# A change to a kernel

A Trainium2 kernel in raw Bass. Each change is traced through the code before it is run; then its result is given, and at the end why.

## The reference

~~~python
import numpy as np
import jax
import jax.numpy as jnp
def _softmax(x, axis=-1):
    return jax.nn.softmax(x, axis=axis)
def _gelu(x):
    return jax.nn.gelu(x, approximate=True)
def _silu(x):
    return jax.nn.silu(x)
def _sigmoid(x):
    return jax.nn.sigmoid(x)
def _layernorm(x, axis=-1, eps=1e-05):
    m = jnp.mean(x, axis=axis, keepdims=True)
    v = jnp.var(x, axis=axis, keepdims=True)
    return (x - m) / jnp.sqrt(v + eps)
def _scatter_add(tgt, idx, src, axis=0):
    return tgt.at[idx].add(src)
def _segment_sum(src, seg, n):
    return jax.ops.segment_sum(src, seg, n)
kernel_name = 'mk_adj_preln_d1_adj_r2_a7ce50'
def setup_inputs(seed: int=0):
    np.random.seed(seed)
    _w = jnp.asarray
    def _rec_inputs():
        import jax
        import jax.numpy as jnp
        _gk = jax.random.key(seed)
        x = -0.0005207 + 1.001 * jax.random.normal(jax.random.fold_in(_gk, 1), (8192, 128), jnp.float32)
        _w = (1.0 + jnp.arange(8192, dtype=jnp.float32)) ** (-0.5)
        _w = _w / _w.mean()
        _pij = jnp.clip(0.000488281 * _w[:, None] * _w[None, :], 0.0, 1.0)
        _a = jax.random.uniform(jax.random.fold_in(_gk, 2), (8192, 8192)) < _pij
        _a = jnp.logical_or(_a, jnp.eye(8192, dtype=bool))
        _af = _a.astype(jnp.float32)
        _af = _af * jax.random.uniform(jax.random.fold_in(_gk, 3), (8192, 8192), jnp.float32, 0.05, 1)
        adj = _af
        return (x, adj)
    x, adj = _rec_inputs()
    def _L0_gnn_setup():
        import jax, jax.numpy as jnp
        import numpy as np
        N = 4096
        D_IN = 128
        D_OUT = 128
        key = jax.random.key(seed)
        k1, k2, k3 = jax.random.split(key, 3)
        x = jax.random.normal(k1, (N, D_IN), dtype=jnp.float32)
        adj = jax.random.uniform(k2, (N, N), dtype=jnp.float32)
        W = jax.random.normal(k3, (D_OUT, D_IN), dtype=jnp.float32) * (1.0 / np.sqrt(D_IN))
        return {'x': x, 'adj': adj, 'W': W}
    _L0_gnn_all = _L0_gnn_setup()
    _L0_gnn_in = {k: v for k, v in _L0_gnn_all.items() if k in ('W',)}
    del _L0_gnn_all
    return {'x': x, 'adj': adj, 'L0_gnn_W': _L0_gnn_in['W']}
def reference(x, adj, L0_gnn_W):
    import jax
    import jax.numpy as jnp
    def _L0_gnn_ref(x, adj, W):
        import jax, jax.numpy as jnp
        import numpy as np
        N = 4096
        D_IN = 128
        D_OUT = 128
        A_hat = adj + jnp.eye(adj.shape[0], dtype=adj.dtype)
        d_inv_sqrt = jnp.sum(A_hat, axis=1) ** (-0.5)
        A_norm = d_inv_sqrt[:, None] * A_hat * d_inv_sqrt[None, :]
        support = x @ W.T
        out = A_norm @ support
        return jax.nn.relu(out)
    h = jnp.maximum(_layernorm(x, axis=-1), 0.0)
    x = x + _L0_gnn_ref(h, adj, L0_gnn_W)
    return x
_drawn_inputs = setup_inputs
def setup_inputs(seed=0):
    import zlib
    import numpy as np
    out = dict(_drawn_inputs(seed))
    spreads = {}
    factors = {}
    for name, (base, spread) in spreads.items():
        noise = np.random.default_rng([zlib.crc32(name.encode()), seed]).standard_normal(out[name].shape)
        drawn = base * np.exp(spread * noise) if base else spread * noise
        out[name] = jnp.asarray(drawn.astype(out[name].dtype))
    for name, factor in factors.items():
        out[name] = (out[name] * factor).astype(out[name].dtype)
    return out
~~~

## The kernel

This version passes the check below. Lines that stand in the diff are not repeated here, as marked.

~~~python
import concourse.bass as bass
from concourse import mybir
from contextlib import ExitStack
F32 = mybir.dt.float32
ALU = mybir.AluOpType
ACT = mybir.ActivationFunctionType
AXX = mybir.AxisListType.X
P = 128
# ... lines 9 to 24 stand in the diff
        self.block, self.summed = kind != "far", kind != "again"
        self.chunk = 0
class Plan:
    def __init__(self, G):
        self.G = G
        last_kept = [min(g + BANDS[g], G - 1) for g in range(G)]
        near_left = [list(range(last_kept[g] + 1)) for g in range(G)]
        again_left = [list(range(last_kept[g] + 1, G)) for g in range(G)]
        self.far_chunks = []
        far_left = []
        for g in range(G):
            wide = (G - 1 - last_kept[g])
            cuts = [c * wide // (-(-wide // SUB)) for c in range(-(-wide // SUB) + 1)] if wide else [0]
            self.far_chunks.append(len(cuts) - 1)
            row = []
            for a in range(SUB):
                for k in range(len(cuts) - 1):
                    r = Load("far", g, last_kept[g] + 1 + cuts[k], a, (cuts[k + 1] - cuts[k]) * B)
                    r.chunk = k
                    row.append(r)
            far_left.append(row)
        far_unsummed = [len(row) for row in far_left]
        unsummed = [0] * G
        rows_left = [G] * G
        self.loads, self.blocks, self.sessions, self.slots, self.parked_rows = [], [], [], [], []
        events, later = [], []
        ready = [None] * G
        begun = [False] * G
        slot_busy = [None] * SLOTS
        slot_free_at = [0.0] * SLOTS
        flight, to_add, to_sum, waiting, units = [], [], [], [], []
        act_jobs, dve_jobs, pe_jobs, pool_jobs = [], [], [], []
        holder = {}
# ... lines 58 to 69 stand in the diff
            later.append((at, n, what))
        def summed(n, at):
            i = self.loads[n].strip
            unsummed[i] -= 1
            if not (unsummed[i] or near_left[i]):
                pe_jobs.append((at + US_LAG, US_MIX, "mix", i))
        def end_session(i, at):
            s = holder.pop(i)
            if not rows_left[i]:
                s["how"] = "gather"
                dve_jobs.append((at, 0.7, "gather", s["no"]))
            elif i in parked:
                s["how"] = "merge"
                dve_jobs.append((at, 0.7, "merge", s["no"]))
            else:
                s["how"] = "park"
                parked.add(i)
                self.parked_rows.append(i)
                act_jobs.append((at, 0.6, "park", s["no"]))
        def may(what, arg):
            if what == "gather":
                return total_free <= t
            if what == "project":
                return aux_free <= t
            if what == "mix":
# ... lines 95 to 101 stand in the diff
                    return jobs.pop(k)
            return None
        while len(self.blocks) < G * G or dve_jobs or act_jobs or pe_jobs or pool_jobs or holder:
            t += step
            assert t < 3000
            for x in [x for x in later if x[0] <= t]:
                later.remove(x)
                k = self.slots[x[1]]
                slot_busy[k].discard(x[2])
                if not slot_busy[k]:
                    slot_busy[k] = None
                    slot_free_at[k] = t
            for x in [x for x in flight if x[0] <= t]:
                flight.remove(x)
                n = x[1]
                r = self.loads[n]
                if r.kind == "first":
                    to_add.append(n)
                if r.kind == "far":
                    to_sum.append(n)
                elif r.strip != r.column:
                    waiting.append((n, t + 0.1))
            if len(hidden_at) < min(g + 1, G) and (not hidden_at or hidden_at[-1] and hidden_at[-1] <= t):
                put(t, "x", len(hidden_at))
                dve_jobs.append((t + 8, 2.4, "normalise", len(hidden_at)))
                hidden_at.append(None)
# ... lines 128 to 135 stand in the diff
                if run in choice:
# ... lines 137 to 157 stand in the diff
                    self.slots.append(slot)
                    put(t, "fetch", n)
                    dma = max(dma, t - step) + US_MB * r.columns / (4 * B if r.kind == "far" else B)
                    slot_busy[slot] = {k for k, on in (("multiply", r.block), ("sum", r.summed)) if on}
                    self.loads.append(r)
                    if r.kind == "first":
                        unsummed[r.strip] += 1
                    flight.append((dma + US_LAND, n))
            if pool <= t:
                job = pick(pool_jobs)
                if job:
                    _, took, what, arg = job
                    put(t, what, arg)
                    pool = max(pool, t - step) + took
                    if what == "eye":
                        waiting.append((arg, pool + 0.1))
                    elif what == "scale":
                        act_jobs.append((pool + US_LAG, US_HIDDEN, "hidden", arg))
            if dve <= t:
                job = pick(dve_jobs)
                if job:
                    _, took, what, arg = job
                    put(t, what, arg)
                    dve = max(dve, t - step) + took
# ... lines 182 to 189 stand in the diff
                        normal_at[arg] = dve + 1.5
                    elif what == "merge" or what == "gather":
                        s = self.sessions[arg]
                        bank_free.append((dve, s["bank"], s))
                        if what == "gather":
                            total_free = float("inf")
                            gathered.append((dve, s["row"]))
                            pe_jobs.append((dve + 0.8, 1.6, "project", s["row"]))
                elif to_add:
                    n = to_add.pop(0)
                    r = self.loads[n]
                    put(t, "reduce", n)
                    start = max(dve, t - step)
                    dve = start + US_FIRST + (US_ADD if begun[r.strip] else 0.0)
                    begun[r.strip] = True
                    release(n, "sum", start + 1.3)
                    summed(n, dve)
                    if r.strip == r.column:
                        pool_jobs.append((start + 1.4, US_EYE, "eye", n))
            if act <= t:
                job = pick(act_jobs)
                if job:
                    _, took, what, arg = job
                    put(t, what, arg)
                    act = max(act, t - step) + took
                    if what == "park":
                        s = self.sessions[arg]
# ... lines 217 to 223 stand in the diff
                    n = to_sum.pop(0)
                    r = self.loads[n]
                    put(t, "sum", n)
                    act = max(act, t - step) + 0.3 + r.columns / 1200
                    release(n, "sum", act)
                    far_unsummed[r.strip] -= 1
                    if not far_unsummed[r.strip]:
                        dve_jobs.append((act + US_LAG, 0.5, "far", r.strip))
            units += [x for x in waiting if ready[self.loads[x[0]].column] is not None
                      and max(ready[self.loads[x[0]].column], x[1]) <= t]
            waiting = [x for x in waiting if x not in units]
            if pe <= t:
                job = pick(pe_jobs)
                open_bank = [b for b in bank_free if b[0] <= t]
                able = [x for x in units if self.loads[x[0]].strip in holder] if not open_bank else units
                if job:
                    _, took, what, arg = job
                    put(t, what, arg)
# ... lines 242 to 250 stand in the diff
                elif able:
                    x = able[0]
                    units.remove(x)
                    n = x[0]
                    i = self.loads[n].strip
                    if i not in holder:
                        open_bank.sort(key=lambda b: b[0])
                        bank_free.remove(open_bank[0])
                        s = dict(no=len(self.sessions), row=i, bank=open_bank[0][1], former=open_bank[0][2],
                                 begin=len(self.blocks))
                        self.sessions.append(s)
                        holder[i] = s
                    s = holder[i]
                    s["end"] = len(self.blocks)
                    put(t, "block", len(self.blocks))
                    self.blocks.append((n, s))
                    pe = max(pe, t - step) + US_BLOCK
                    release(n, "multiply", pe)
                    rows_left[i] -= 1
                    if not rows_left[i]:
                        end_session(i, pe + 0.2)
            for i in list(holder):
                idle = not any(self.loads[x[0]].strip == i for x in units)
                soon = any(self.loads[x[0]].strip == i and ready[self.loads[x[0]].column] is not None for x in waiting)
                soon = soon or any(self.loads[n].strip == i and self.loads[n].block
                                   and ready[self.loads[n].column] is not None for _, n in flight)
                if len(holder) == NACC and idle and not soon and i < G - 1 and not any(b[0] <= t + 4 for b in bank_free):
                    end_session(i, max(t, pe) + 0.2)
        self.x_after = [0, 0] + [k + 1 for k, (_, row) in enumerate(gathered) if row in parked]
        assert len(self.x_after) >= G
        for k, (_, row) in enumerate(gathered):
            after = self.x_after[k]
            put(gathered[after - 1][0] if after else max(ready), "again_x", row)
        self.timeline = [what for _, _, what in sorted(events)]
        self.us = t
def gcn_kernel(nc, x, adj, adj_t, wT, out):
    G = x.shape[0]
    D = P
    EPS = 1e-5
    plan = Plan(G)
    loads, blocks, timeline = plan.loads, plan.blocks, plan.timeline
    adj_rows = adj.rearrange("(g a p) e -> g a p e", a=SUB, p=P)
    ctx = ExitStack()
    with ctx:
        def sb(name, shape, dt=F32):
            return ctx.enter_context(nc.sbuf_tensor(name, shape, dt))
        def pb(name):
            return ctx.enter_context(nc.psum_tensor(name, [P, B], F32))
        def sem(name):
            return ctx.enter_context(nc.semaphore(name))
        parks = [e[1] for e in timeline if e[0] == "park"]
        merges = [e[1] for e in timeline if e[0] == "merge"]
        gathers = [e[1] for e in timeline if e[0] == "gather"]
        row_of = [s["row"] for s in plan.sessions]
        parked_rows = plan.parked_rows
# ... lines 306 to 312 stand in the diff
        factor = sb("factor", [P, G, SUB])
        minus_half = sb("minus_half", [P, SUB])
        ones = sb("ones", [P, 1])
# ... lines 316 to 322 stand in the diff
        minus_mean = sb("minus_mean", [P, SUB])
        rstd = sb("rstd", [P, SUB])
# ... lines 325 to 331 stand in the diff
        aux = pb("aux")
        landed = [sem(f"landed{k}") for k in range(SLOTS)]
        w_in = sem("w_in")
# ... lines 335 to 340 stand in the diff
        multiplied = sem("multiplied")
        far_summed = sem("far_summed")
        halved = sem("halved")
        folded = sem("folded")
        row_added = sem("row_added")
        far_reduced = sem("far_reduced")
        far_total_ready = sem("far_total_ready")
        mixed = sem("mixed")
        degree_ready = sem("degree_ready")
        factor_ready = sem("factor_ready")
        scale_ready = sem("scale_ready")
        parked_ready = sem("parked_ready")
        merged_ready = sem("merged_ready")
        stats_ready = sem("stats_ready")
        moments_ready = sem("moments_ready")
        var_ready = sem("var_ready")
        rstd_ready = sem("rstd_ready")
# ... lines 358 to 363 stand in the diff
        slots = plan.slots
        uses, former = [], []
        for n, k in enumerate(slots):
            uses.append(slots[:n].count(k))
            former.append(max((m for m in range(n) if slots[m] == k), default=None))
        far_no, half_no, block_no, eye_no = {}, {}, {}, {}
        row_adds = [0] * G
        added = 0
        for e in timeline:
            if e[0] == "sum":
                far_no[e[1]] = len(far_no) + 1
            elif e[0] == "reduce":
                half_no[e[1]] = len(half_no) + 1
                added += 1
                row_adds[loads[e[1]].strip] = added
            elif e[0] == "eye":
                eye_no[e[1]] = len(eye_no) + 1
            elif e[0] == "block":
                block_no[blocks[e[1]][0]] = e[1] + 1
        def there(eng, n):
            eng.wait_ge(landed[slots[n]], 16 * (uses[n] + 1))
        def slot_free(eng, n):
            m = former[n]
            if m in far_no:
                eng.wait_ge(far_summed, far_no[m])
            if m in half_no:
                eng.wait_ge(halved, half_no[m])
            if m in block_no:
                eng.wait_ge(multiplied, block_no[m])
        def row_sums(g):
            return S[:, g].rearrange("p t d -> p (t d)")
        def parked_there(eng, k):
            row = row_of[k]
            eng.wait_ge(parked_ready, parked_rows.index(row) + 1)
# ... lines 398 to 403 stand in the diff
            for e in timeline:
                if e[0] == "fetch":
                    n = e[1]
                    r = loads[n]
                    if former[n] is not None:
                        slot_free(sp, n)
                    to = slot[slots[n]][:].rearrange("p t i -> p (t i)")
                    if r.block:
                        sp.dma_start(to, adj_t[r.strip, r.column]).then_inc(landed[slots[n]], 16)
                    else:
# ... lines 414 to 419 stand in the diff
            nc.gpsimd.memset(ident[:], 0.0).then_inc(consts_ready, 1)
            nc.gpsimd.memset(minus_half[:], -0.5).then_inc(consts_ready, 1)
            nc.gpsimd.memset(ones[:], 1.0).then_inc(consts_ready, 1)
            pool.wait_ge(consts_ready, 3)
            nc.gpsimd.affine_select(out=ident[:], in_=ident[:], compare_op=ALU.not_equal, fill=1.0, base=0,
                                    pattern=[[-1, P]], channel_multiplier=1).then_inc(ident_ready, 1)
            pool.wait_ge(ident_ready, 1)
            again = stores = 0
            for e in timeline:
                if e[0] == "eye":
                    n = e[1]
                    pool.wait_ge(halved, half_no[n])
                    for t in range(SUB):
                        own = slot[slots[n]][:, t, t * P:(t + 1) * P]
                        last = nc.gpsimd.tensor_tensor(out=own, in0=own, in1=ident[:], op=ALU.add)
# ... lines 435 to 452 stand in the diff
                    pool.wait_ge(var_ready, g + 1)
                    if g >= 1:
                        pool.wait_ge(scale_ready, g)
                    nc.gpsimd.tensor_tensor(out=rstd[:], in0=variance[:], in1=minus_half[:],
                                            op=ALU.pow).then_inc(rstd_ready, 1)
                    pool.wait_ge(rstd_ready, g + 1)
                    nc.gpsimd.tensor_tensor(out=shift[:], in0=minus_mean[:], in1=rstd[:],
                                            op=ALU.mult).then_inc(shift_ready, 1)
                elif e[0] == "scale":
                    g = e[1]
                    pool.wait_ge(degree_ready, g + 1)
                    nc.gpsimd.tensor_tensor(out=factor[:, g, :], in0=degree[:], in1=minus_half[:],
                                            op=ALU.pow).then_inc(factor_ready, 1)
# ... lines 466 to 476 stand in the diff
            for e in timeline:
                if e[0] == "sum":
                    n = e[1]
                    r = loads[n]
                    there(act, n)
                    if r.strip >= 2:
                        act.wait_ge(far_total_ready, r.strip - 1)
                    piece = slot[slots[n]][:].rearrange("p t i -> p (t i)")[:, 0:r.columns]
                    nc.scalar.activation(piece, piece, ACT.Copy,
                                         accum_out=far_sums[:, r.strip % 2, r.part, r.chunk:r.chunk + 1]).then_inc(
                        far_summed, 1)
                elif e[0] == "park":
                    s = plan.sessions[e[1]]
                    act.wait_ge(multiplied, s["end"] + 1)
                    nc.scalar.copy(parked[:, parked_rows.index(s["row"]), :],
                                   acc[s["bank"]][:]).then_inc(parked_ready, 1)
                elif e[0] == "hidden":
# ... lines 494 to 539 stand in the diff
                    dve.wait_ge(x_in, 16 * (g + 1))
                    for s in range(SUB):
                        last = nc.vector.bn_stats(stats[:, s, :], xg[:, s, :])
                    last.then_inc(stats_ready, 1)
                    dve.wait_ge(stats_ready, g + 1)
                    for s in range(SUB):
                        last = nc.vector.bn_aggr(moments[:, s, :], stats[:, s, :])
                    last.then_inc(moments_ready, 1)
                    dve.wait_ge(moments_ready, g + 1)
                    if g >= 1:
                        dve.wait_ge(shift_ready, g)
                    nc.vector.tensor_scalar(minus_mean[:], moments[:, :, 0], -1.0, None, ALU.mult)
                    nc.vector.tensor_scalar(variance[:], moments[:, :, 1], EPS, None, ALU.add).then_inc(var_ready, 1)
                elif e[0] == "far":
                    g = e[1]
                    chunks = plan.far_chunks[g]
                    if g >= 2:
                        dve.wait_ge(degree_ready, g - 1)
                    if chunks:
                        dve.wait_ge(far_summed, max(far_no[n] for n in far_no if loads[n].strip == g))
                        nc.vector.tensor_reduce(far_total[:, g % 2], far_sums[:, g % 2, :, 0:chunks], AXX,
                                                ALU.add).then_inc(far_reduced, 1)
                        far_folds += 1
                        dve.wait_ge(far_reduced, far_folds)
                        nc.vector.tensor_scalar(far_total[:, g % 2], far_total[:, g % 2], 1.0, None,
                                                ALU.add).then_inc(far_total_ready, 1)
                    else:
                        nc.vector.memset(far_total[:, g % 2], 1.0).then_inc(far_total_ready, 1)
                elif e[0] == "degree":
                    g = e[1]
                    dve.wait_ge(mixed, g + 1)
                    dve.wait_ge(far_total_ready, g + 1)
                    if g >= 1:
                        dve.wait_ge(factor_ready, g)
# ... lines 574 to 583 stand in the diff
                    dve.wait_ge(multiplied, s["end"] + 1)
                    parked_there(dve, e[1])
                    home = parked[:, parked_rows.index(s["row"]), :]
                    nc.vector.tensor_tensor(out=home, in0=acc[s["bank"]][:], in1=home,
                                            op=ALU.add).then_inc(merged_ready, 1)
# ... lines 589 to 603 stand in the diff
            fins = 0
            for e in timeline:
                if e[0] == "block":
                    k = e[1]
                    n, s = blocks[k]
                    r = loads[n]
                    if k == s["begin"] and s["former"]:
                        former_session = s["former"]
                        if former_session["how"] == "park":
                            pe.wait_ge(parked_ready, parks.index(former_session["no"]) + 1)
                        elif former_session["how"] == "merge":
# ... lines 615 to 625 stand in the diff
                elif e[0] == "mix":
                    g = e[1]
                    pe.wait_ge(row_added, row_adds[g])
                    if g == 0:
                        pe.wait_ge(consts_ready, 3)
                    else:
                        pe.wait_ge(degree_ready, g)
                    for a in range(SUB):
                        last = nc.tensor.matmul(aux[:, a:a + 1], row_sums(g)[:, a * P:(a + 1) * P], ones[:],
# ... lines 635 to 650 stand in the diff
    import concourse.bacc as bacc
    from concourse.bass_utils import run_bass_kernel_spmd
    nc = bacc.Bacc("TRN2", target_bir_lowering=False, num_devices=1, dynamic_dma_scratch_size=1024)
    G = x.shape[0] // B
    arrays = {"x": np.ascontiguousarray(x.reshape(G, SUB, P, P).transpose(0, 2, 1, 3)),
              "adj": np.ascontiguousarray(adj),
              "adj_t": np.ascontiguousarray(adj.reshape(G, B, G, SUB, P).transpose(0, 2, 4, 3, 1)).reshape(
                  G, G, P, SUB * B),
              "w": np.ascontiguousarray(L0_gnn_W.T)}
    aps = [nc.dram_tensor(n, a.shape, mybir.dt.from_np(a.dtype), kind="ExternalInput").ap() for n, a in arrays.items()]
    out = nc.dram_tensor("out", arrays["x"].shape, F32, kind="ExternalOutput").ap()
    gcn_kernel(nc, *aps, out)
    result = run_bass_kernel_spmd(nc, [arrays], core_ids=[0]).results[0]["out"]
    return result.transpose(0, 2, 1, 3).reshape(x.shape)
~~~

## The check

Each version is built for the chip and then run in the instruction-level simulator with its race detector on. The run must end, and the outputs must be finite and agree with the reference within bounds. A version can fail by a data race, a semaphore race, a deadlock, NaN or inf, wrong values, a read of memory that it has not written, or a refusal by the build. The simulator fills memory that was never written with NaN and refuses most reads of bytes that still belong to an earlier tile.

## Change 1, to the kernel above

~~~diff
--- before.py
+++ after.py
@@ -9,16 +9,17 @@
 SUB = 4
 B = P * SUB
 BANDS = (3,) * 16
-SLOTS = 18
+SLOTS = 19
 NACC = 7
 BACKLOG = (5,) * 16
 KEEP_FREE = 1
 LEAST = (2,) * 17
-US_MB = 2.8
-US_LAND = 2.2
+FAR_LAST = (0,) * 16
+SOON = 1
+US_START, US_MB, US_LAND = 0.7, 2.52, 2.3
 US_BLOCK = 3.45
-US_FIRST, US_ADD, US_LAG = 2.1, 0.7, 0.2
-US_MIX, US_DEGREE, US_SCALE, US_HIDDEN, US_EYE = 1.0, 0.4, 1.7, 2.1, 2.1
+US_FIRST, US_ADD, US_LAG = 2.05, 0.75, 0.15
+US_MIX, US_DEGREE, US_SCALE, US_HIDDEN, US_EYE = 1.0, 0.3, 1.6, 1.8, 3.8
 class Load:
     def __init__(self, kind, strip, column, part, columns):
         self.kind, self.strip, self.column, self.part, self.columns = kind, strip, column, part, columns
@@ -58,12 +59,13 @@
         bank_free = [(0.0, b, None) for b in range(NACC)]
         parked = set()
         hidden_at, normal_at, gathered = [], {}, []
-        t, step = 8.0, 0.1
+        t, step = US_START, 0.1
         dma = t
         act = dve = pe = pool = 0.0
         g, run = 0, None
         total_free = aux_free = 0.0
         dve_jobs += [(t, 0.4, "far", h) for h in range(G) if not far_left[h] and h < 2]
+        mixed_at, far_at, degrees = {}, {}, 0
         def put(at, *what):
             events.append((at, len(events), what))
         def release(n, what, at):
@@ -95,7 +97,11 @@
                 return aux_free <= t
             if what == "scale":
                 return normal_at.get(arg, 1e9) <= t
+            if what == "far":
+                return degrees >= arg - 1
             return True
+        def known(b):
+            return ready[b] is not None or SOON and not near_left[b] and not far_left[b]
         def pick(jobs):
             for k, job in enumerate(jobs):
                 if job[0] <= t and may(job[2], job[3]):
@@ -128,8 +134,8 @@
             if dma <= t and None in slot_busy:
                 while g < G and not (near_left[g] or far_left[g]):
                     g += 1
-                ahead = len(units) + sum(ready[self.loads[x[0]].column] is not None for x in waiting) + sum(
-                    self.loads[n].block and ready[self.loads[n].column] is not None for _, n in flight)
+                ahead = len(units) + sum(known(self.loads[x[0]].column) for x in waiting) + sum(
+                    self.loads[n].block and known(self.loads[n].column) for _, n in flight)
                 r = None
                 choice = [("first", h) for h in range(g, G if g >= G - 1 else G - 1)]
                 choice += [("again", i) for i in range(min(g + 1, G))]
@@ -137,21 +143,22 @@
                     choice = [run] + choice
                 for k, (kind, i) in enumerate(choice):
                     left = again_left[i] if kind == "again" else near_left[i]
-                    known = [b for b in left if ready[b] is not None]
-                    if known and ((kind, i) == run or len(known) >= min(len(left), LEAST[g])):
-                        r = Load(kind, i, known[0], 0, B)
+                    usable = [b for b in left if known(b)]
+                    if usable and ((kind, i) == run or len(usable) >= min(len(left), LEAST[g])):
+                        r = Load(kind, i, usable[0], 0, B)
                         break
                 if not (r and (g == G or ahead < BACKLOG[g])):
-                    if g < G and far_left[g]:
+                    fresh = [b for b in near_left[g] if not known(b)] if g < G else []
+                    if g < G and far_left[g] and not (FAR_LAST[g] and fresh):
                         r = far_left[g][0]
-                    elif g < G and [b for b in near_left[g] if ready[b] is None]:
-                        r = Load("first", g, [b for b in near_left[g] if ready[b] is None][0], 0, B)
-                if r and r.block and ready[r.column] is None and slot_busy.count(None) < KEEP_FREE:
+                    elif fresh:
+                        r = Load("first", g, fresh[0], 0, B)
+                if r and r.block and not known(r.column) and slot_busy.count(None) < KEEP_FREE:
                     r = None
                 if r:
                     left = {"far": far_left, "again": again_left, "first": near_left}[r.kind][r.strip]
                     left.remove(r if r.kind == "far" else r.column)
-                    if r.block and ready[r.column] is not None:
+                    if r.block and known(r.column):
                         run = (r.kind, r.strip)
                     n = len(self.loads)
                     slot = min((k for k in range(SLOTS) if slot_busy[k] is None), key=lambda k: slot_free_at[k])
@@ -182,8 +189,15 @@
                     if what == "add":
                         aux_free = dve + 0.3
                         put(dve + 1.0, "store", arg)
+                    elif what == "far":
+                        far_at[arg] = dve
+                        if arg in mixed_at:
+                            dve_jobs.append((max(dve, mixed_at[arg]), US_DEGREE, "degree", arg))
                     elif what == "degree":
                         aux_free = dve + 0.1
+                        degrees += 1
+                        if arg + 2 < G and not self.far_chunks[arg + 2]:
+                            dve_jobs.append((dve, 0.4, "far", arg + 2))
                         pool_jobs.append((dve + US_LAG, US_SCALE, "scale", arg))
                     elif what == "normalise":
                         put(dve, "spread", arg)
@@ -217,7 +231,7 @@
                         bank_free.append((act, s["bank"], s))
                     elif what == "hidden":
                         hidden_at[arg] = act
-                        ready[arg] = act + US_LAG
+                        ready[arg] = act - took + 0.6
                     elif what == "finish":
                         dve_jobs.append((act + 0.3, 0.8, "add", arg))
                 elif to_sum:
@@ -242,9 +256,9 @@
                     pe = max(pe, t - step) + took
                     aux_free = float("inf")
                     if what == "mix":
-                        dve_jobs.append((pe + US_LAG, US_DEGREE, "degree", arg))
-                        if arg + 2 < G and not self.far_chunks[arg + 2]:
-                            dve_jobs.append((pe + 2 * US_LAG, 0.4, "far", arg + 2))
+                        mixed_at[arg] = pe + US_LAG
+                        if arg in far_at:
+                            dve_jobs.append((max(far_at[arg], mixed_at[arg]), US_DEGREE, "degree", arg))
                     else:
                         total_free = pe
                         act_jobs.append((pe + US_LAG, 1.6, "finish", arg))
@@ -306,7 +320,7 @@
         slot = [sb(f"slot{k}", [P, SUB, B]) for k in range(SLOTS)]
         S = sb("S", [P, G, SUB, D])
         parked = sb("parked", [P, len(parked_rows), B])
-        halves = [sb(f"halves{k}", [P, 2, B]) for k in range(2)]
+        halves = sb("halves", [P, 2, B])
         far_sums = sb("far_sums", [P, 2, SUB, max(plan.far_chunks)])
         far_total = sb("far_total", [P, 2, SUB])
         degree = sb("degree", [P, SUB])
@@ -316,7 +330,7 @@
         ident = sb("ident", [P, P])
         w_t = sb("w_t", [P, D])
         xg = sb("xg", [P, SUB, D])
-        total = sb("total", [P, B])
+        total = halves[:, 1]
         stats = sb("stats", [P, SUB, 6])
         moments = sb("moments", [P, SUB, 2])
         variance = sb("variance", [P, SUB])
@@ -325,7 +339,7 @@
         shift = sb("shift", [P, SUB])
         scale = sb("scale", [P, SUB])
         bias = sb("bias", [P, SUB])
-        x_out = [xg[:], halves[0][:, 0].rearrange("p (t d) -> p t d", t=SUB)]
+        x_out = [xg[:], halves[:, 0].rearrange("p (t d) -> p t d", t=SUB)]
         x_out += [parked[:, parked_rows.index(row_of[gathers[k - 1]]), :].rearrange("p (t d) -> p t d", t=SUB)
                   for k in plan.x_after[2:]]
         acc = [pb(f"acc{r}") for r in range(NACC)]
@@ -335,6 +349,7 @@
         x_in = sem("x_in")
         x_out_in = [sem(f"x_out_in{k}") for k in range(G)]
         stored = sem("stored")
+        last_stored = sem("last_stored")
         consts_ready = sem("consts_ready")
         ident_ready = sem("ident_ready")
         eye_added = sem("eye_added")
@@ -358,6 +373,7 @@
         shift_ready = sem("shift_ready")
         s_ready = sem("s_ready")
         total_ready = sem("total_ready")
+        last_total = sem("last_total")
         projected = sem("projected")
         relu_ready = sem("relu_ready")
         fin_ready = sem("fin_ready")
@@ -398,6 +414,9 @@
             earlier = [m for m in merges if row_of[m] == row and m < k]
             if earlier:
                 eng.wait_ge(merged_ready, merges.index(earlier[-1]) + 1)
+        final_banks = [b for b in range(NACC) if b != plan.sessions[gathers[-1]]["bank"]][:SUB]
+        def projection(k, a):
+            return acc[final_banks[a]][:, 0:D] if k == G - 1 else aux[:, a * D:(a + 1) * D]
         block = ctx.enter_context(nc.Block())
         @block.sync
         def _(sp):
@@ -414,6 +433,10 @@
                         first = r.column * B
                         sp.dma_start(to[:, 0:r.columns], adj_rows[r.strip, r.part][:, first:first + r.columns]).then_inc(
                             landed[slots[n]], 16)
+            last_row = [e[1] for e in timeline if e[0] == "store"][-1]
+            sp.wait_ge(fin_ready, G)
+            sp.dma_start(out[last_row], x_out[G - 1]).then_inc(last_stored, 16)
+            sp.wait_ge(last_stored, 16)
         @block.gpsimd
         def _(pool):
             pool.dma_start(w_t[:], wT[:, :]).then_inc(w_in, 16)
@@ -435,18 +458,19 @@
                     last.then_inc(eye_added, 1)
                 elif e[0] == "x":
                     if e[1] >= 1:
-                        pool.wait_ge(s_ready, e[1])
+                        pool.wait_ge(s_ready, SUB * e[1])
                     pool.dma_start(xg[:], x[e[1]]).then_inc(x_in, 16)
                 elif e[0] == "again_x":
                     if again == 0:
-                        pool.wait_ge(s_ready, G)
+                        pool.wait_ge(s_ready, SUB * G)
                     if plan.x_after[again]:
                         pool.wait_ge(total_ready, plan.x_after[again])
                     pool.dma_start(x_out[again], x[e[1]]).then_inc(x_out_in[again], 16)
                     again += 1
                 elif e[0] == "store":
-                    pool.wait_ge(fin_ready, stores + 1)
-                    pool.dma_start(out[e[1]], x_out[stores]).then_inc(stored, 16)
+                    if stores < G - 1:
+                        pool.wait_ge(fin_ready, stores + 1)
+                        pool.dma_start(out[e[1]], x_out[stores]).then_inc(stored, 16)
                     stores += 1
                 elif e[0] == "spread":
                     g = e[1]
@@ -466,11 +490,11 @@
                     pool.wait_ge(factor_ready, g + 1)
                     pool.wait_ge(shift_ready, g + 1)
                     if g >= 1:
-                        pool.wait_ge(s_ready, g)
+                        pool.wait_ge(s_ready, SUB * g)
                     nc.gpsimd.tensor_tensor(out=scale[:], in0=rstd[:], in1=factor[:, g, :], op=ALU.mult)
                     nc.gpsimd.tensor_tensor(out=bias[:], in0=shift[:], in1=factor[:, g, :],
                                             op=ALU.mult).then_inc(scale_ready, 1)
-            pool.wait_ge(stored, 16 * G)
+            pool.wait_ge(stored, 16 * (G - 1))
         @block.scalar
         def _(act):
             fins = 0
@@ -494,46 +518,40 @@
                     g = e[1]
                     act.wait_ge(scale_ready, g + 1)
                     for s in range(SUB):
-                        last = nc.scalar.activation(S[:, g, s, :], xg[:, s, :], ACT.Relu, bias=bias[:, s:s + 1],
-                                                    scale=scale[:, s:s + 1])
-                    last.then_inc(s_ready, 1)
+                        nc.scalar.activation(S[:, g, s, :], xg[:, s, :], ACT.Relu, bias=bias[:, s:s + 1],
+                                             scale=scale[:, s:s + 1]).then_inc(s_ready, 1)
                 elif e[0] == "finish":
                     i = e[1]
-                    act.wait_ge(projected, fins + 1)
                     for s in range(SUB):
-                        part = aux[:, s * D:(s + 1) * D]
-                        last = nc.scalar.activation(part, part, ACT.Relu, scale=factor[:, i, s:s + 1])
-                    last.then_inc(relu_ready, 1)
+                        part = projection(fins, s)
+                        act.wait_ge(projected, SUB * fins + (s + 1 if fins == G - 1 else SUB))
+                        nc.scalar.activation(part, part, ACT.Relu, scale=factor[:, i, s:s + 1]).then_inc(relu_ready, 1)
                     fins += 1
         @block.vector
         def _(dve):
             begun = [0] * G
             rounds = folds = fins = adds = far_folds = 0
-            halves_used = [0, 0]
             for e in timeline:
                 if e[0] == "reduce":
                     n = e[1]
                     g = loads[n].strip
                     there(dve, n)
-                    two = halves[rounds % 2]
-                    if halves_used[rounds % 2]:
-                        dve.wait_ge(row_added, halves_used[rounds % 2])
-                    nc.vector.tensor_tensor(out=two[:], in0=slot[slots[n]][:, 0:2], in1=slot[slots[n]][:, 2:4],
+                    if rounds:
+                        dve.wait_ge(row_added, rounds)
+                    nc.vector.tensor_tensor(out=halves[:], in0=slot[slots[n]][:, 0:2], in1=slot[slots[n]][:, 2:4],
                                             op=ALU.add).then_inc(halved, 1)
                     dve.wait_ge(halved, rounds + 1)
                     if begun[g]:
-                        nc.vector.tensor_tensor(out=two[:, 0], in0=two[:, 0], in1=two[:, 1],
+                        nc.vector.tensor_tensor(out=halves[:, 0], in0=halves[:, 0], in1=halves[:, 1],
                                                 op=ALU.add).then_inc(folded, 1)
                         folds += 1
                         dve.wait_ge(folded, folds)
-                        dve.wait_ge(row_added, begun[g])
-                        nc.vector.tensor_tensor(out=row_sums(g), in0=row_sums(g), in1=two[:, 0],
+                        nc.vector.tensor_tensor(out=row_sums(g), in0=row_sums(g), in1=halves[:, 0],
                                                 op=ALU.add).then_inc(row_added, 1)
                     else:
-                        nc.vector.tensor_tensor(out=row_sums(g), in0=two[:, 0], in1=two[:, 1],
+                        nc.vector.tensor_tensor(out=row_sums(g), in0=halves[:, 0], in1=halves[:, 1],
                                                 op=ALU.add).then_inc(row_added, 1)
                     rounds += 1
-                    halves_used[(rounds - 1) % 2] = rounds
                     begun[g] = rounds
                 elif e[0] == "normalise":
                     g = e[1]
@@ -574,10 +592,17 @@
                     nc.vector.tensor_tensor(out=degree[:], in0=aux[:, 0:SUB], in1=far_total[:, g % 2],
                                             op=ALU.add).then_inc(degree_ready, 1)
                 elif e[0] == "add":
-                    dve.wait_ge(relu_ready, adds + 1)
                     dve.wait_ge(x_out_in[adds], 16)
-                    nc.vector.tensor_tensor(out=x_out[adds], in0=aux[:].rearrange("p (t d) -> p t d", t=SUB),
-                                            in1=x_out[adds], op=ALU.add).then_inc(fin_ready, 1)
+                    if adds < G - 1:
+                        dve.wait_ge(relu_ready, SUB * (adds + 1))
+                        nc.vector.tensor_tensor(out=x_out[adds], in0=aux[:].rearrange("p (t d) -> p t d", t=SUB),
+                                                in1=x_out[adds], op=ALU.add).then_inc(fin_ready, 1)
+                    else:
+                        for a in range(SUB):
+                            dve.wait_ge(relu_ready, SUB * adds + a + 1)
+                            last = nc.vector.tensor_tensor(out=x_out[adds][:, a], in0=projection(adds, a),
+                                                           in1=x_out[adds][:, a], op=ALU.add)
+                        last.then_inc(fin_ready, 1)
                     adds += 1
                 elif e[0] == "merge":
                     s = plan.sessions[e[1]]
@@ -589,15 +614,22 @@
                 elif e[0] == "gather":
                     s = plan.sessions[e[1]]
                     if fins >= 1:
-                        dve.wait_ge(projected, fins)
+                        dve.wait_ge(projected, SUB * fins)
                     dve.wait_ge(multiplied, s["end"] + 1)
-                    if s["row"] in parked_rows:
+                    if s["row"] in parked_rows and fins == G - 1:
                         parked_there(dve, e[1])
-                        nc.vector.tensor_tensor(out=total[:], in0=acc[s["bank"]][:],
+                        for a in range(SUB):
+                            at = slice(a * P, (a + 1) * P)
+                            nc.vector.tensor_tensor(out=total[:, at], in0=acc[s["bank"]][:, at],
+                                                    in1=parked[:, parked_rows.index(s["row"]), at],
+                                                    op=ALU.add).then_inc(total_ready if a == SUB - 1 else last_total, 1)
+                    elif s["row"] in parked_rows:
+                        parked_there(dve, e[1])
+                        nc.vector.tensor_tensor(out=total, in0=acc[s["bank"]][:],
                                                 in1=parked[:, parked_rows.index(s["row"]), :],
                                                 op=ALU.add).then_inc(total_ready, 1)
                     else:
-                        nc.vector.tensor_copy(total[:], acc[s["bank"]][:]).then_inc(total_ready, 1)
+                        nc.vector.tensor_copy(total, acc[s["bank"]][:]).then_inc(total_ready, 1)
                     fins += 1
         @block.tensor
         def _(pe):
@@ -615,11 +647,11 @@
                             pe.wait_ge(merged_ready, merges.index(former_session["no"]) + 1)
                         else:
                             pe.wait_ge(total_ready, gathers.index(former_session["no"]) + 1)
-                    pe.wait_ge(s_ready, r.column + 1)
                     there(pe, n)
                     if r.column == r.strip:
                         pe.wait_ge(eye_added, eye_no[n])
                     for t in range(SUB):
+                        pe.wait_ge(s_ready, SUB * r.column + t + 1)
                         last = nc.tensor.matmul(acc[s["bank"]][:], S[:, r.column, t, :], slot[slots[n]][:, t],
                                                 start=k == s["begin"] and t == 0, stop=k == s["end"] and t == SUB - 1)
                     last.then_inc(multiplied, 1)
@@ -635,16 +667,21 @@
                                                 start=True, stop=True)
                     last.then_inc(mixed, 1)
                 elif e[0] == "project":
-                    pe.wait_ge(total_ready, fins + 1)
+                    in_parts = fins == G - 1 and e[1] in parked_rows
+                    if not in_parts:
+                        pe.wait_ge(total_ready, fins + 1)
                     if fins == 0:
                         pe.wait_ge(degree_ready, G)
                         pe.wait_ge(w_in, 16)
                     else:
                         pe.wait_ge(fin_ready, fins)
                     for s in range(SUB):
-                        last = nc.tensor.matmul(aux[:, s * D:(s + 1) * D], total[:, s * P:(s + 1) * P], w_t[:],
-                                                start=True, stop=True)
-                    last.then_inc(projected, 1)
+                        if in_parts and s < SUB - 1:
+                            pe.wait_ge(last_total, s + 1)
+                        elif in_parts:
+                            pe.wait_ge(total_ready, G)
+                        nc.tensor.matmul(projection(fins, s), total[:, s * P:(s + 1) * P], w_t[:],
+                                         start=True, stop=True).then_inc(projected, 1)
                     fins += 1
 def kernel(x, adj, L0_gnn_W):
     import numpy as np
~~~

### Trace

1. Hunks in order.
 - Constants: SLOTS 18 to 19, new timing numbers, FAR_LAST, SOON.
 - Planner: `t` starts at 0.7; `known(b)` replaces readiness for fetch choice; "far" jobs are gated on `degrees`; "degree" is queued after both mix and far; `ready[arg] = act - took + 0.6`.
 - Buffers: `halves` becomes one [P,2,B]; `total = halves[:, 1]`; `x_out[1]` is `halves[:, 0]`.
 - Semaphores: `last_stored` and `last_total` are new; `s_ready`, `projected`, `relu_ready` count per quarter.
 - The last row projects into four `acc` banks, in parts, and is stored from sync.

2. Space. G = 8192/512 = 16. Slots take 19 * 8192 = 155648 bytes per partition. `S` takes 32768. `parked` has at most 15 rows, since row 15 is refused by `i < G - 1`: 30720. `halves` takes 4096, `xg` 2048, `w_t` and `ident` 1024. That is 226304. The small ones are `factor` 256, `stats` 96, `far_sums` 2*4*3*4 = 96, `far_total`, `moments` 32 each, and several of 16: roughly 700, about 227000. The 224 KiB are 229376; minus the requested 1024 of scratch, 228352. It fits by about 1.3 KB. The growth is 8192 - 4096 - 2048 = 2048. Semaphores are 19 + 16 plus 31, below the 256 on the core, of which some are reserved.

3. Does the single `halves` get overwritten while in use? Round 0 has no wait. Round r waits `row_added >= r`, and every earlier round increments it once in its final instruction, which is behind its fold. Round 5 writes `halves` only after round 4 has read both halves. The removed `wait_ge(row_added, begun[g])` is implied, as `begun[g] <= rounds`. The read after the first add stays behind `halved, rounds + 1`, the fold behind `folded`.

4. Can `total` alias a live reduction? A gather requires every column of its row, column 15 included. Its session waits `multiplied`; that block waited `s_ready` up to 64; hidden 15 waited scale 15, degree 15, mix 15, and mix 15 waited `row_added, row_adds[15]`; the other strips are covered by their own mixes through `degree_ready, g`. So every reduce has completed before the first write of `total`. The x load into `halves[:, 0]` comes behind `pool.wait_ge(s_ready, SUB * G)` at `again == 0`, earlier on the same queue. Halves 0 and 1 are disjoint bytes.

5. Count of `s_ready`. Hidden g makes 4g+1..4g+4. Block column c, quarter t waits 4c+t+1: column 0 waits 1,2,3,4; column 7 waits 29..32; column 15 waits 61..64. ScalarE is strict FIFO, so the count names the quarter. X load g waits 4g, scale g waits 4g before overwriting `scale` and `bias`. All consumers were converted.

6. Does an earlier `ready` deadlock? The hidden event is put at its start, and blocks become eligible 0.6 later, so each block stays behind its hidden event in the timeline. Queues merely wait in hardware. `known` affects only fetching: a column is known early when its strip's first and far loads have all been issued. A strip's own diagonal can never be known while in `near_left`, so strips still close in order and mixes stay in order.

7. Order of far events: `far_total_ready` is a count, so far 12 before far 11 would let degree 11 pass its wait of 12 too early. Far 12 is queued at degree 10; far 11 at the end of the sums of strip 11. Degree 10 comes about 9 us after the last issue of strip 10 (2.5 transfer, 2.3 landing, 2.8 reduce, 1.0 mix and lags). Far 11 is four quarter loads, about 2.5 us, plus landing and a sum. At closing of strip 10, `known(10)` adds the held column-10 blocks of strips 7 to 10 to `ahead`, pushing it towards BACKLOG 5, which sends the DMA to `far_left[11]` promptly. The order cannot be proved without running the planner; the old code queued far 12 earlier still, at the mix. A residual risk stays.

8. Can degree g stand before normalise g-1 on the vector queue? It waits `factor_ready, g`, from scale g-1, behind spread g-1 on the pool, which needs normalise g-1. Tightest is strip 14: normalise 13 comes about 12 us after degree 12 (scale 1.6, hidden 1.8, load 8). Strips 13 and 14 need at least four and three further loads, 17 us. Strip 15 is only offered when g >= 14 and has 16 columns. It holds, with moderate margin.

9. Far gating: `degrees >= arg - 1` matches `dve.wait_ge(degree_ready, g - 1)`. Degree is placed after far and mix, and `aux_free` is infinite until degree, so a second mix cannot jump in.

10. Finish for rows 0..14. Project k yields `projected` 4k+1..4k+4; ACT waits 4k+4 before touching `aux`, so TensorE is out of that bank. The add waits `relu_ready` 4(k+1); the next project waits `fin_ready, k + 1`. Gather k waits `projected` 4k before rewriting `total`. No bank is shared at once.

11. Last row. `final_banks` takes four of the six banks other than the last gather's. Are they evacuated? Every other row was gathered before; a park in such a bank was awaited through `parked_there`, a merge through `merged_ready`, and the last row's own parks by its own gather before `last_total` reaches 1. `fin_ready` 15 covers the other gathers. TensorE writes bank a while the vector engine reads the gather's bank and ACT works on an earlier one: different banks. `last_total` gives 1,2,3 and `total_ready` 16 for part 3, matching the waits for s = 0..3. ACT waits 61..64; the adds wait `relu_ready` 61..64.

12. Operands: the final add has one PSUM input and one SBUF input, all fp32 [P,128]; matmul output is 128 columns at a bank start. `total` is an AP, and its uses dropped `[:]` or slice it legally.

13. Last store. Pool stores 15 rows and waits 16*15 = 240. Sync waits `fin_ready` 16, which only the last add raises, and stores `x_out[15]` for the last "store" row, then waits 16. The vector queue is FIFO, so the last add covers the three before it. The assert gives at least 14 parked rows, so `x_out[15]` exists; at worst its buffer waits for gather 16's `total_ready`, before the adds.

14. Weighing: no certain fault. The riskiest new access is the final projection into `acc` banks; `pe.wait_ge(fin_ready, fins)` with `last_total` closes it. What remains is the event order chosen by the planner (steps 7 and 8), where a failure would be a data race or a deadlock. The forecast is a pass.

Verdict before the run: it passes the check (chance of passing: 77 in 100).

### Result

The version passed the check.

## Why change 1 passed

A near version failed with a data race:

~~~text
PsumBankConflict: PSUM bank conflict (core 0): Activation READ(aux) and the earlier PE WRITE(aux) both use PSUM bank 7, partitions 0-31, and nothing orders them: the earlier instruction is PE instruction #780 and engine Activation is only synchronized with PE instructions through #777.
Prior Instruction I-5402 :  PE Matmult out=[dt.float32@aux_set+384:[[512, 128], [1, 128]]] in=[dt.float32@w_t_set:[[128, 128], [1, 128]], dt.float32@halves_set+896:[[1024, 128], [1, 128]]] start_tensor_calc=True stop_tensor_calc=True tile_size=(128, 128) tile_position=(0, 0)  update:S[projected]++1
[cut]
~~~

From that version to this one:

~~~diff
--- before.py
+++ after.py
@@ -415,4 +415,7 @@
             if earlier:
                 eng.wait_ge(merged_ready, merges.index(earlier[-1]) + 1)
+        final_banks = [b for b in range(NACC) if b != plan.sessions[gathers[-1]]["bank"]][:SUB]
+        def projection(k, a):
+            return acc[final_banks[a]][:, 0:D] if k == G - 1 else aux[:, a * D:(a + 1) * D]
         block = ctx.enter_context(nc.Block())
         @block.sync
@@ -521,11 +524,10 @@
                     i = e[1]
                     for s in range(SUB):
-                        part = aux[:, s * D:(s + 1) * D]
-                        act.wait_ge(projected, SUB * fins + s + 1)
+                        part = projection(fins, s)
+                        act.wait_ge(projected, SUB * fins + (s + 1 if fins == G - 1 else SUB))
                         nc.scalar.activation(part, part, ACT.Relu, scale=factor[:, i, s:s + 1]).then_inc(relu_ready, 1)
                     fins += 1
         @block.vector
         def _(dve):
-            parts = [slice(a, a + 1) for a in range(SUB)]
             begun = [0] * G
             rounds = folds = fins = adds = far_folds = 0
@@ -592,10 +594,14 @@
                 elif e[0] == "add":
                     dve.wait_ge(x_out_in[adds], 16)
-                    for part in parts if adds == G - 1 else [slice(0, SUB)]:
-                        dve.wait_ge(relu_ready, SUB * adds + part.stop)
-                        last = nc.vector.tensor_tensor(out=x_out[adds][:, part],
-                                                       in0=aux[:].rearrange("p (t d) -> p t d", t=SUB)[:, part],
-                                                       in1=x_out[adds][:, part], op=ALU.add)
-                    last.then_inc(fin_ready, 1)
+                    if adds < G - 1:
+                        dve.wait_ge(relu_ready, SUB * (adds + 1))
+                        nc.vector.tensor_tensor(out=x_out[adds], in0=aux[:].rearrange("p (t d) -> p t d", t=SUB),
+                                                in1=x_out[adds], op=ALU.add).then_inc(fin_ready, 1)
+                    else:
+                        for a in range(SUB):
+                            dve.wait_ge(relu_ready, SUB * adds + a + 1)
+                            last = nc.vector.tensor_tensor(out=x_out[adds][:, a], in0=projection(adds, a),
+                                                           in1=x_out[adds][:, a], op=ALU.add)
+                        last.then_inc(fin_ready, 1)
                     adds += 1
                 elif e[0] == "merge":
@@ -675,5 +681,5 @@
                         elif in_parts:
                             pe.wait_ge(total_ready, G)
-                        nc.tensor.matmul(aux[:, s * D:(s + 1) * D], total[:, s * P:(s + 1) * P], w_t[:],
+                        nc.tensor.matmul(projection(fins, s), total[:, s * P:(s + 1) * P], w_t[:],
                                          start=True, stop=True).then_inc(projected, 1)
                     fins += 1
~~~

The riskiest point is the finish, which now counts `projected` once per quarter. The near version used `act.wait_ge(projected, SUB * fins + s + 1)` while all four projections went to `aux`. Its message reports an Activation read of `aux` and PE instruction #780, which writes `aux_set+384`, the fourth quarter. Activation was synchronized only through #777, so it was likely on the first quarter (#777 to #780 being the four). The columns differ but the bank is the same, and the PSUM skill page says two engines may not be in one bank and quadrant at once, disjoint columns included. The message applies the same rule.

The passing version closes this in two ways. For the first 15 rows to finish, ACT waits for `SUB * fins + SUB`, so all four writes to `aux` are done before it reads, and the add waits for `SUB * (adds + 1)`. For the last row, `projection(k, a)` gives each quarter its own bank from `final_banks`, which leaves out the bank of the last gather. PE on quarter a+1, ACT on quarter a, and the vector engine in the gather's bank or on a quarter ACT has finished therefore stay in different banks. Earlier users of those banks are covered by `pe.wait_ge(fin_ready, fins)` and, for a row in parts, by `last_total`. A chip run is not run.

The trace in hindsight. The forecast was right. Steps 10 and 11 decided it: the full-quarter wait on `aux` and separate banks for the last row are exactly what the near version lacked. Step 8 is off by one in "Strip 15 is only offered when g >= 14": the code has `range(g, G if g >= G - 1 else G - 1)`, and with G = 16 strip 15 is offered from g = 15. Its conclusion does not depend on that. The far order of step 7 and the degree order of step 8 were left as estimates; the pass settles them for this one plan. Step 2's total, 226304 bytes plus the small buffers, recounts correctly, and the build accepted it.

To carry over. When a completion wait on PSUM results is split into parts, check which bank each part lies in: a consumer on another engine may start after its own part only if the producer's remaining parts go to other banks or quadrants, or wait for that consumer.
